# A change to a kernel

A Trainium2 kernel in raw Bass. Each change is traced through the code before it is run; then its result is given, and at the end why.

## The inputs

From the reference program:

~~~python
kernel_name = 'mk_gnn_preln_d1_gnn_r8_7db78e'
~~~

The reference program's inputs, by name, type and shape:

~~~text
x: float32 [6250, 64]
src: int32 [200000]
dst: int32 [200000]
edge_attr_64: float32 [200000, 64]
L0_gnn_Wq: float32 [3, 64, 64]
L0_gnn_bq: float32 [3, 64]
L0_gnn_Wk: float32 [3, 64, 64]
L0_gnn_bk: float32 [3, 64]
L0_gnn_Wv: float32 [3, 64, 64]
L0_gnn_bv: float32 [3, 64]
L0_gnn_We: float32 [3, 64, 64]
L0_gnn_Ws: float32 [3, 64, 64]
L0_gnn_bs: float32 [3, 64]
L0_gnn_ln_gamma: float32 [2, 64]
L0_gnn_ln_beta: float32 [2, 64]
~~~

## The kernel

This version passes the check below. Parts that the changes do not touch are left out, as marked.

~~~python
from contextlib import ExitStack
import numpy as np
import concourse.bass as bass
from concourse import mybir
F32 = mybir.dt.float32
I32 = mybir.dt.int32
ALU = mybir.AluOpType
ACT = mybir.ActivationFunctionType
AX = mybir.AxisListType.X
N, E, D, LAYERS = 6250, 200000, 64, 3
P = 128
EPS = 1e-5
BLOCKS = -(-N // P)
# ... lines 14 to 25 stand in the diff
NG = 7
GROUPS = BLOCKS // NG
# ... lines 28 to 35 stand in the diff
            return ctx.enter_context(nc.sbuf_tensor(name, shape, dt))
        def sem(name):
            return ctx.enter_context(nc.semaphore(name))
        iota_i = sb("iota_i", [P, STEPS], I32)
        iota_row = sb("iota_row", [P, STEPS])
# ... lines 41 to 103 stand in the diff
        work = sb("work", [P, BLOCKS, D])
        stat = sb("stat", [P, BLOCKS])
        spread = sb("spread", [P, BLOCKS])
        deviation = sb("deviation", [P, BLOCKS])
        inverse = sb("inverse", [P, BLOCKS])
# ... lines 109 to 116 stand in the diff
        wk_sb = sb("wk_sb", [D, ZW])
        wv_sb = sb("wv_sb", [2 * D, D])
        ws_sb = sb("ws_sb", [HW, D])
        wqk = sb("wqk", [D + 1, ZW])
        gamma_sb = sb("gamma_sb", [P, D])
        beta_sb = sb("beta_sb", [P, D])
        bank = [ctx.enter_context(nc.psum_tensor(f"bank{i}", [P, 512], F32)) for i in range(8)]
        dst_row, alpha_row = bank[0], bank[1]
# ... lines 125 to 168 stand in the diff
                sp.dma_start(wk_sb[:, :], w_keys[bass.ds(l, 1), :, :].rearrange("o a b -> (o a) b")).then_inc(weights_in, 16)
            def load_out_weights(l):
                sp.dma_start(wv_sb[:, :], w_values[bass.ds(l, 1), :, :].rearrange("o a b -> (o a) b")).then_inc(s_w, 16)
                sp.dma_start(ws_sb[:, :], w_skip[bass.ds(l, 1), :, :].rearrange("o a b -> (o a) b")).then_inc(s_w, 16)
            def load_norm(l):
                sp.dma_start(gamma_sb[:, :], gamma[bass.ds(l, 1), :].partition_broadcast(P)).then_inc(s_norm, 16)
                sp.dma_start(beta_sb[:, :], beta[bass.ds(l, 1), :].partition_broadcast(P)).then_inc(s_norm, 16)
            def store_h(l):
                sp.wait_ge(h_ready, l + 1)
                sp.dma_start(node_view(h_table), hx[:, :, 0:D]).then_inc(h_stored, 16)
                sp.wait_ge(qq_ready, (l + 1) * GROUPS)
# ... lines 180 to 215 stand in the diff
                load_out_weights(l)
                load_norm(l)
                sp.wait_ge(wqk_ready, l + 1)
                sp.sem_inc(passed_sp, 1)
                load_weights(l + 1)
                edge_phase(l)
# ... lines 222 to 224 left out
            sp.wait_ge(out_ready, 1)
            whole = N // P
            sp.dma_start(out[0:whole * P, :].rearrange("(b p) d -> p b d", p=P), work[:, 0:whole, :]).then_inc(s_out, 16)
            sp.dma_start(out[whole * P:N, :], work[0:N - whole * P, whole, :]).then_inc(s_out, 16)
            sp.wait_ge(s_out, 32)
        @block.gpsimd
# ... lines 231 to 253 stand in the diff
            return t.rearrange("p (o d) -> p o d", o=1).broadcast_to([P, BLOCKS, t.shape[1]])
        @block.vector
        def _(dve):
            V = nc.vector
            def chain(name, base=0):
                n = [0]
                def step(instruction):
                    n[0] += 1
# ... lines 262 to 337 stand in the diff
                did(V.tensor_scalar(spread[:, :], stat[:, :], 1.0 / D, None, ALU.mult))
                did(V.tensor_tensor(work[:, :, :], src, spread_over(spread[:, :], D), ALU.subtract))
                did(V.tensor_tensor(new[:, :, :], work[:, :, :], work[:, :, :], ALU.mult))
                did(V.tensor_reduce(stat[:, :], new[:, :, :], AX, ALU.add))
                V.tensor_scalar(spread[:, :], stat[:, :], 1.0 / D, EPS, ALU.mult, ALU.add).then_inc(variance_ready, 1)
                dve.wait_ge(deviation_ready, n + 1)
# ... lines 344 to 353 left out
                return finish
            def keep_qq(n):
                with dve.Fori(0, GROUPS) as g:
                    dve.wait_ge(qq_done, n * GROUPS + g + 1)
                    for k, i in enumerate(range(0, NG, 3)):
                        m = min(3, NG - i)
# ... lines 360 to 384 stand in the diff
                dve.wait_ge(barred_ready, g + 1)
                dve.wait_ge(alpha_row_ready, g + 1)
                dve.sem_inc(passed_dve, 1)
                V.tensor_tensor_reduce(masked[:, u % 2, :], alpha_row[:, 0:C], barred[:, u % 2, :], 1.0, LOW, ALU.add, ALU.max,
                                       max_step[:, u:u + 1]).then_inc(max_step_ready, 1)
                dve.wait_ge(less_before_ready, g + 1)
# ... lines 391 to 430 stand in the diff
                V.reciprocal(inverse[:, :], stat[:, :]).then_inc(weights_ready, 1)
                dve.wait_ge(weights_ready, l + 1)
                dve.sem_inc(passed_dve, 1)
                with dve.Fori(0, GROUPS) as g:
                    V.tensor_tensor(mean_g[:, :, :], u_all[:, bass.ds(g * NG, NG), 0:2 * D],
                                    spread_over(inverse[:, bass.ds(g * NG, NG)], 2 * D), ALU.mult).then_inc(mean_ready, 1)
# ... lines 437 to 452 left out
            did = chain(last_dve)
# ... lines 454 to 462 left out
        def _(act):
            A = nc.scalar
            def barred_of(g, u):
                act.wait_ge(at_node_ready, g + 1)
                A.activation(barred[:, u % 2, :], at_node[:, u % 2, :], ACT.Copy, bias=LOW, scale=-LOW)\
                    .then_inc(barred_ready, 1)
            def step(g, u, ahead=True):
                act.wait_ge(less_now_ready, g + 2)
                A.activation(prob_row[:, u % 2, :], masked[:, u % 2, :], ACT.Exp, bias=less_now[:, u:u + 1])\
                    .then_inc(prob_row_ready, 1)
# ... lines 473 to 490 stand in the diff
                A.activation(wqk[:, :], bank[7][0:D + 1, 0:ZW], ACT.Copy, scale=float(D) ** -0.5).then_inc(wqk_ready, 1)
                with act.Fori(0, GROUPS) as g:
                    A.activation(hx_g[:, :, 0:D + 1], hx[:, bass.ds(g * NG, NG), 0:D + 1], ACT.Copy).then_inc(hx_g_ready, 1)
                    act.wait_ge(qt_done, n * GROUPS + g + 1)
                    A.activation(ht[0:D + 1, 0:4, :], bank[0][0:D + 1, :].rearrange("p (i n) -> p i n", n=P), ACT.Copy)
                    A.activation(ht[0:D + 1, 4:NG, :], bank[1][0:D + 1, 0:(NG - 4) * P].rearrange("p (i n) -> p i n", n=P),
# ... lines 497 to 519 left out
            outputs(LAYERS - 1)
            act.wait_ge(shifted_ready, 1)
            A.activation(exps[:, :, :], work[:, :, :], ACT.Exp).then_inc(exp_ready, 1)
            act.wait_ge(sum_ready, 1)
            A.activation(deviation[:, :], spread[:, :], ACT.Ln).then_inc(log_ready, 1)
# ... lines 525 to 595 stand in the diff
                pe.wait_ge(wqk_ready, n + 1)
                pe.sem_inc(passed_pe, 1)
                with pe.Fori(0, GROUPS) as g:
                    pe.wait_ge(hx_g_ready, n * GROUPS + g + 1)
                    for i in range(NG):
                        last = T.transpose(bank[i // 4][0:D + 1, (i % 4) * P:(i % 4 + 1) * P],
# ... lines 602 to 604 left out
                    for i in range(NG):
                        last = product(bank[2 + i // 3][:, (i % 3) * ZW:(i % 3 + 1) * ZW], ht[0:D + 1, i, :], wqk[:, :])
                    last.then_inc(qq_done, 1)
                    pe.wait_ge(qq_ready, n * GROUPS + g + 1)
            def outputs(l):
                pe.wait_ge(s_w, (l + 1) * 32)
                pe.sem_inc(passed_pe, 1)
                with pe.Fori(0, GROUPS) as g:
                    pe.wait_ge(mean_ready, l * GROUPS + g + 1)
                    for i in range(NG):
                        last = T.transpose(bank[i // 4][:, (i % 4) * P:(i % 4 + 1) * P],
# ... lines 616 to 618 left out
                    for i in range(NG):
                        last = T.transpose(bank[2 + i // 4][0:HW, (i % 4) * P:(i % 4 + 1) * P],
# ... lines 621 to 624 left out
                    for i in range(NG):
                        product(bank[4][:, i * D:(i + 1) * D], zt[:, i, :], wv_sb[:, :], True, False)
                        last = product(bank[4][:, i * D:(i + 1) * D], ht[:, i, :], ws_sb[:, :], False, True)
# ... lines 628 to 636 left out
def kernel(x, src, dst, edge_attr_64, L0_gnn_Wq, L0_gnn_bq, L0_gnn_Wk, L0_gnn_bk, L0_gnn_Wv, L0_gnn_bv, L0_gnn_We,
# ... lines 638 to 641 left out
    src, dst, edge_attr = np.asarray(src), np.asarray(dst), np.asarray(edge_attr_64)
    wq, wk, wv, we, ws = map(np.asarray, (L0_gnn_Wq, L0_gnn_Wk, L0_gnn_Wv, L0_gnn_We, L0_gnn_Ws))
    bq, bk, bv, bs = (np.asarray(b)[:, None, :] for b in (L0_gnn_bq, L0_gnn_bk, L0_gnn_bv, L0_gnn_bs))
    def turned(a):
        return a.transpose(0, 2, 1)
    dst_padded = np.concatenate([dst, np.full(EPAD - E, FAR, dst.dtype)])
# ... lines 648 to 655 stand in the diff
        "w_values": np.concatenate([wv, we], axis=1),
        "w_skip": np.concatenate([ws, bs, bv], axis=1),
        "gamma": np.asarray(L0_gnn_ln_gamma),
        "beta": np.asarray(L0_gnn_ln_beta),
    }
# ... lines 661 to 665 left out
~~~

## The check

Each version is built for the chip and then run in the instruction-level simulator with its race detector on. The run must end, and the outputs must be finite and agree with the reference within bounds. A version can fail by a data race, a semaphore race, a deadlock, NaN or inf, wrong values, a read of memory that it has not written, or a refusal by the build. The simulator fills memory that was never written with NaN and refuses most reads of bytes that still belong to an earlier tile.

## Change 1, to the kernel above

~~~diff
--- before.py
+++ after.py
@@ -14,12 +14,17 @@
 NPAD = BLOCKS * P
 TILES = 4
 C = TILES * P
-LOG_C = C.bit_length() - 1
-SLOTS = 4
-STEPS = -(-(E // C + BLOCKS) // SLOTS) * SLOTS
-ROUNDS = STEPS // SLOTS
-SAMPLE = 32
-EPAD = P * BLOCKS * SAMPLE
+CHUNKS = 392
+SLOTS = 8
+ROUNDS = CHUNKS // SLOTS
+EPAD = CHUNKS * C
+ROWS = EPAD // P
+ROW_BLOCKS = -(-ROWS // P)
+CHUNK_BLOCKS = -(-CHUNKS // P)
+ROW_GROUPS = -(-ROW_BLOCKS // 4)
+STEPS = CHUNKS + BLOCKS - 1
+BODY = 4
+LATE = 4
 FAR = 1 << 20
 ZW = 2 * D + 1
 HW = D + 2
@@ -28,8 +33,8 @@
 LOW = -1e30
 NORM_OPS, MEAN_OPS = 7, 1
 LOWER = -1e35
-assert EPAD >= E + C and GROUPS * NG == BLOCKS
-def program(nc, x, ends, dst_rows, edge_attr, wq_t, w_keys, w_values, w_skip, gamma, beta, out):
+assert EPAD >= E and CHUNKS % SLOTS == 0 and STEPS % BODY == 0 and GROUPS * NG == BLOCKS
+def program(nc, x, src_rows, dst_rows, dst_last, edge_attr, wq_t, w_keys, w_values, w_skip, gamma, beta, out):
     h_table = nc.dram_tensor("h_table", (NPAD, D), F32).ap()
     with ExitStack() as ctx:
         def sb(name, shape, dt=F32):
@@ -41,63 +46,36 @@
         iota_pi = sb("iota_pi", [P, 1], I32)
         iota_p = sb("iota_p", [P, 1])
         ident = sb("ident", [P, P])
-        ones = sb("ones", [P, 1])
-        dst_all = sb("dst_all", [P, BLOCKS * SAMPLE], I32)
-        below = sb("below", [P, BLOCKS + 1, BLOCKS])
-        limits = sb("limits", [P, BLOCKS + 1])
-        limit_p = sb("limit_p", [P, 1])
-        coarse = sb("coarse", [P, BLOCKS + 1])
-        row_f = sb("row_f", [P, 1])
-        row_i = sb("row_i", [P, 1], I32)
-        window = sb("window", [P, SAMPLE], I32)
-        fine = sb("fine", [P, SAMPLE])
-        fine_n = sb("fine_n", [P, 1])
-        start_col = sb("start_col", [P, 1])
-        shift_a = sb("shift_a", [P, P])
-        shift_b = sb("shift_b", [P, P])
-        next_less = sb("next_less", [P, P])
-        less_prev = sb("less_prev", [P, P])
-        earlier = sb("earlier", [P, P])
-        n_edges = sb("n_edges", [P, 1])
-        end_col = sb("end_col", [P, 1])
-        end_step = sb("end_step", [P, 1])
-        n_i = sb("n_i", [P, 1], I32)
-        n_shifted = sb("n_shifted", [P, 1], I32)
-        n_steps = sb("n_steps", [P, 1])
-        first_step = sb("first_step", [P, 1])
-        base = sb("base", [P, 1])
-        base_step = sb("base_step", [P, 1])
-        begun = sb("begun", [P, STEPS])
-        left_f = sb("left_f", [1, STEPS])
-        left_i = sb("left_i", [1, STEPS], I32)
-        left_t = sb("left_t", [1, STEPS], I32)
-        left_n = sb("left_n", [1, STEPS])
-        step_tiles = sb("step_tiles", [1, STEPS], I32)
-        is_later = sb("is_later", [P, P])
-        at_f = sb("at_f", [1, STEPS])
-        at_c = sb("at_c", [1, STEPS])
-        step_edge = sb("step_edge", [1, STEPS], I32)
-        step_block = sb("step_block", [1, STEPS], I32)
+        rows_f = sb("rows_f", [P, 2, ROW_BLOCKS, P])
+        dst_f = sb("dst_f", [P, ROW_BLOCKS * P])
+        src_i = sb("src_i", [P, ROW_BLOCKS * P], I32)
+        last_i = sb("last_i", [P, CHUNK_BLOCKS], I32)
+        last_b = sb("last_b", [P, CHUNK_BLOCKS], I32)
+        last_f = sb("last_f", [P, CHUNK_BLOCKS])
+        chunk_i = sb("chunk_i", [P, CHUNK_BLOCKS], I32)
+        chunk_f = sb("chunk_f", [P, CHUNK_BLOCKS])
+        steps_to = sb("steps_to", [P, CHUNK_BLOCKS])
+        ones_pp = sb("ones_pp", [P, P])
+        at_chunk = sb("at_chunk", [P, STEPS])
+        step_chunk = sb("step_chunk", [1, STEPS], I32)
+        chunk_steps = sb("chunk_steps", [1, CHUNK_BLOCKS * P], I32)
         node_0 = sb("node_0", [P, STEPS])
         same = sb("same", [P, STEPS])
         cap = sb("cap", [P, STEPS])
-        pair = sb("pair", [P, SLOTS, TILES * 2], I32)
+        index = sb("index", [P, SLOTS, TILES], I32)
         z = sb("z", [P, SLOTS, TILES, ZW])
-        instead = sb("instead", [1, SLOTS * TILES], I32)
-        qq = sb("qq", [P, SLOTS, ZW])
-        rel = sb("rel", [P, SLOTS, TILES])
-        alpha = sb("alpha", [P, SLOTS, TILES])
+        rel = sb("rel", [P, BODY, TILES])
+        alpha = sb("alpha", [P, BODY, TILES])
         at_node = sb("at_node", [P, 2, C])
         barred = sb("barred", [P, 2, C])
         masked = sb("masked", [P, 2, C])
         prob_row = sb("prob_row", [P, 2, C])
         weigh = sb("weigh", [P, 2, TILES, P])
         scratch_z = sb("scratch_z", [P, TILES, ZW])
-        less_before = sb("less_before", [P, SLOTS])
-        max_step = sb("max_step", [P, SLOTS])
-        less_now = sb("less_now", [P, SLOTS])
-        rescale = sb("rescale", [P, SLOTS])
-        total = sb("total", [P, SLOTS, ZW])
+        less_before = sb("less_before", [P, BODY])
+        max_step = sb("max_step", [P, BODY])
+        less_now = sb("less_now", [P, BODY])
+        rescale = sb("rescale", [P, BODY])
         x_in = sb("x_in", [P, BLOCKS, D])
         hx = sb("hx", [P, BLOCKS, HW])
         new = sb("new", [P, BLOCKS, D])
@@ -109,8 +87,11 @@
         u_all = sb("u_all", [P, BLOCKS, ZW])
         mean_g = sb("mean_g", [P, NG, 2 * D])
         hx_g = sb("hx_g", [P, NG, HW])
-        exps = sb("exps", [P, BLOCKS, D])
+        exps = u_all[:, :, 0:D]
         qq_all = sb("qq_all", [P, BLOCKS, ZW])
+        rows_i = qq_all[:, :, :].rearrange("p b d -> p (b d)")[:, 0:2 * ROW_BLOCKS * P].bitcast(I32)\
+            .rearrange("p (k b e) -> p k b e", k=2, e=P)
+        over = work[:, :, :].rearrange("p b d -> p (b d)")[:, 0:CHUNK_BLOCKS * STEPS].rearrange("p (k s) -> p k s", s=STEPS)
         zt = sb("zt", [P, NG, P])
         ht = sb("ht", [HW, NG, P])
         wq_sb = sb("wq_sb", [D, D + 1])
@@ -125,44 +106,51 @@
         q_edge = [bank[2], bank[3]]
         sums = bank[4]
         weigh_t = bank[5]
-        s_x, s_dst, s_w, s_norm, weights_in = map(sem, (
-            "s_x", "s_dst", "s_w", "s_norm", "weights_in"))
-        s_iota, prep_dve, prep_dve2, coarse_ready, pe_prep = map(sem, (
-            "s_iota", "prep_dve", "prep_dve2", "coarse_ready", "pe_prep"))
-        row_ready, s_window, start_ready, n_steps_ready, base_ready = map(sem, (
-            "row_ready", "s_window", "start_ready", "n_steps_ready", "base_ready"))
-        begun_ready, base_step_ready, s_table, rel_ready, dst_row_ready = map(sem, (
-            "begun_ready", "base_step_ready", "s_table", "rel_ready", "dst_row_ready"))
-        at_node_ready, barred_ready, q_edge_ready, alpha_ready, alpha_row_ready = map(sem, (
-            "at_node_ready", "barred_ready", "q_edge_ready", "alpha_ready", "alpha_row_ready"))
-        max_step_ready, less_before_ready, less_now_ready, prob_row_ready, weigh_t_ready = map(sem, (
-            "max_step_ready", "less_before_ready", "less_now_ready", "prob_row_ready", "weigh_t_ready"))
-        tiles_ready, end_ready, end_step_ready, rescale_ready, weigh_ready = map(sem, (
-            "tiles_ready", "end_ready", "end_step_ready", "rescale_ready", "weigh_ready"))
-        sums_ready, total_ready, total_kept, norm_dve, variance_ready = map(sem, (
-            "sums_ready", "total_ready", "total_kept", "norm_dve", "variance_ready"))
-        deviation_ready, h_ready, h_stored, wqk_done, wqk_ready = map(sem, (
-            "deviation_ready", "h_ready", "h_stored", "wqk_done", "wqk_ready"))
-        qt_done, qt_ready, qq_done, qq_ready, mean_dve = map(sem, (
-            "qt_done", "qt_ready", "qq_done", "qq_ready", "mean_dve"))
-        mean_ready, weights_ready, hx_g_ready, hx_h_ready, zt_done = map(sem, (
-            "mean_ready", "weights_ready", "hx_g_ready", "hx_h_ready", "zt_done"))
-        zt_ready, ht_done, ht_ready, new_done, new_ready = map(sem, (
-            "zt_ready", "ht_done", "ht_ready", "new_done", "new_ready"))
-        last_dve, shifted_ready, exp_ready, sum_ready, log_ready = map(sem, (
-            "last_dve", "shifted_ready", "exp_ready", "sum_ready", "log_ready"))
-        out_ready, s_out = map(sem, (
-            "out_ready", "s_out"))
-        pair_loaded = [sem(f"pair_loaded{u}") for u in range(SLOTS)]
+        s_x, s_rows, s_last, rows_ready, rows_turned = map(sem, (
+            "s_x", "s_rows", "s_last", "rows_ready", "rows_turned"))
+        rows_kept, over_ready, steps_turned, table_dve, index_ready = map(sem, (
+            "rows_kept", "over_ready", "steps_turned", "table_dve", "index_ready"))
+        slot_free, chunk_ready, s_w, s_norm, weights_in = map(sem, (
+            "slot_free", "chunk_ready", "s_w", "s_norm", "weights_in"))
+        s_iota, prep_dve, pe_prep, s_table, rel_ready = map(sem, (
+            "s_iota", "prep_dve", "pe_prep", "s_table", "rel_ready"))
+        dst_row_ready, at_node_ready, barred_ready, q_edge_ready, alpha_ready = map(sem, (
+            "dst_row_ready", "at_node_ready", "barred_ready", "q_edge_ready", "alpha_ready"))
+        alpha_row_ready, max_step_ready, less_before_ready, less_now_ready, prob_row_ready = map(sem, (
+            "alpha_row_ready", "max_step_ready", "less_before_ready", "less_now_ready", "prob_row_ready"))
+        weigh_t_ready, rescale_ready, weigh_ready, sums_ready, total_ready = map(sem, (
+            "weigh_t_ready", "rescale_ready", "weigh_ready", "sums_ready", "total_ready"))
+        norm_dve, variance_ready, deviation_ready, h_ready, h_stored = map(sem, (
+            "norm_dve", "variance_ready", "deviation_ready", "h_ready", "h_stored"))
+        wqk_done, wqk_ready, qt_done, qt_ready, qq_done = map(sem, (
+            "wqk_done", "wqk_ready", "qt_done", "qt_ready", "qq_done"))
+        qq_ready, mean_dve, mean_ready, weights_ready, hx_g_ready = map(sem, (
+            "qq_ready", "mean_dve", "mean_ready", "weights_ready", "hx_g_ready"))
+        hx_h_ready, zt_done, zt_ready, ht_done, ht_ready = map(sem, (
+            "hx_h_ready", "zt_done", "zt_ready", "ht_done", "ht_ready"))
+        new_done, new_ready, last_dve, shifted_ready, exp_ready = map(sem, (
+            "new_done", "new_ready", "last_dve", "shifted_ready", "exp_ready"))
+        sum_ready, log_ready, out_ready, s_out = map(sem, (
+            "sum_ready", "log_ready", "out_ready", "s_out"))
         edge_loaded = [sem(f"edge_loaded{u}") for u in range(SLOTS)]
         h_loaded = [sem(f"h_loaded{u}") for u in range(SLOTS)]
         passed_sp, passed_pool, passed_dve, passed_pe = map(sem, ("passed_sp", "passed_pool", "passed_dve", "passed_pe"))
         block = ctx.enter_context(nc.Block())
+        def block_of(s, c):
+            return (s - c).with_bounds(min_val=0, max_val=BLOCKS - 1)
         def node_view(t):
             return t.rearrange("(b p) d -> p b d", p=P)
         @block.sync
         def _(sp):
-            sp.dma_start(dst_all[:, :], dst_rows.rearrange("(p k) c -> p (k c)", p=P)).then_inc(s_dst, 16)
+            whole = ROWS // P
+            for k, rows in enumerate((dst_rows, src_rows)):
+                sp.dma_start(rows_i[:, k, 0:whole, :], rows[0:whole * P, :].rearrange("(b p) e -> p b e", p=P)).then_inc(s_rows, 16)
+                sp.dma_start(rows_i[0:ROWS - whole * P, k, whole, :], rows[whole * P:ROWS, :]).then_inc(s_rows, 16)
+            whole = CHUNKS // P
+            sp.wait_ge(s_last, 1)
+            sp.dma_start(last_i[:, 0:whole], dst_last[0:whole * P, :].rearrange("(k p) o -> p (k o)", p=P),
+                         allow_slow_non_contiguous=True).then_inc(s_last, 16)
+            sp.dma_start(last_i[0:CHUNKS - whole * P, whole:whole + 1], dst_last[whole * P:CHUNKS, :]).then_inc(s_last, 16)
             sp.dma_start(x_in[:, :, :], node_view(x)).then_inc(s_x, 16)
             def load_weights(l):
                 sp.dma_start(wq_sb[:, :], wq_t[bass.ds(l, 1), :, :].rearrange("o a b -> (o a) b")).then_inc(weights_in, 16)
@@ -180,36 +168,31 @@
                 sp.sem_inc(passed_sp, 1)
                 sp.wait_ge(h_stored, (l + 1) * 16)
                 sp.sem_inc(passed_sp, 1)
-            def load_step(s, u):
-                at = sp.value_load(step_edge[0:1, bass.ds(s, 1)], min_val=0, max_val=E)
-                b = sp.value_load(step_block[0:1, bass.ds(s, 1)], min_val=0, max_val=BLOCKS - 1)
-                sp.dma_start(pair[:, u, :].rearrange("p (k o) -> p k o", o=2), ends[bass.ds(at, C), :].rearrange("(k p) o -> p k o", p=P))\
-                    .then_inc(pair_loaded[u], 16)
-                sp.dma_start(z[:, u, :, D:2 * D], edge_attr[bass.ds(at, C), :].rearrange("(k p) d -> p k d", p=P))\
+            def load_chunk(l, c, u):
+                sp.sem_inc(slot_free, 1)
+                sp.dma_start(z[:, u, :, D:2 * D], edge_attr[bass.ds(c * C, C), :].rearrange("(k p) d -> p k d", p=P))\
                     .then_inc(edge_loaded[u], 16)
-                sp.dma_start(qq[:, u, :], qq_all[:, bass.ds(b, 1), :].rearrange("p o d -> p (o d)"))\
-                    .then_inc(edge_loaded[u], 16)
-            def keep_total(l, s, u):
-                b = sp.value_load(step_block[0:1, bass.ds(s, 1)], min_val=0, max_val=BLOCKS - 1)
-                sp.wait_ge(total_ready, l * STEPS + s + 2)
-                sp.wait_ge(total_kept, (l * STEPS + s + SLOTS) * 16)
-                sp.dma_start(u_all[:, bass.ds(b, 1), :].rearrange("p o d -> p (o d)"), total[:, u, :])\
-                    .then_inc(total_kept, 16)
+            def tell_chunk(n, u):
+                sp.wait_ge(edge_loaded[u], n * 16)
+                sp.sem_inc(passed_sp, 1)
+                sp.wait_ge(h_loaded[u], n * 16 * TILES)
+                sp.sem_inc(chunk_ready, 1)
             def edge_phase(l):
                 for u in range(SLOTS):
-                    load_step(u, u)
+                    load_chunk(l, u, u)
+                for u in range(SLOTS - LATE):
+                    tell_chunk(l * ROUNDS + 1, u)
                 with sp.Fori(0, ROUNDS - 1) as r:
                     for u in range(SLOTS):
-                        s = r * SLOTS + u
-                        keep_total(l, s, u)
-                        load_step(s + SLOTS, u)
-                for u in range(SLOTS):
-                    s = STEPS - SLOTS + u
-                    keep_total(l, s, u)
+                        c = r * SLOTS + u
+                        steps = sp.value_load(chunk_steps[0:1, bass.ds(c, 1)], min_val=1, max_val=STEPS)
+                        sp.wait_ge(sums_ready, l * STEPS + steps)
+                        load_chunk(l, c + SLOTS, u)
+                        late = u + SLOTS - LATE
+                        tell_chunk(l * ROUNDS + r + 1 + late // SLOTS, late % SLOTS)
+                for u in range(SLOTS - LATE, SLOTS):
+                    tell_chunk((l + 1) * ROUNDS, u)
             load_weights(0)
-            sp.wait_ge(total_ready, 1)
-            for u in range(SLOTS):
-                sp.dma_start(u_all[:, u, :], total[:, u, :]).then_inc(total_kept, 16)
             sp.wait_ge(s_table, 1)
             store_h(0)
             with sp.Fori(0, LAYERS - 1) as l:
@@ -231,23 +214,20 @@
         def _(pool):
             pool.iota(iota_i[:, :], [[1, STEPS]], base=0, channel_multiplier=0).then_inc(s_iota, 1)
             pool.iota(iota_pi[:, :], [[0, 1]], base=0, channel_multiplier=1).then_inc(s_iota, 1)
-            pool.wait_ge(row_ready, 1)
-            pool.indirect_dma_start(window[0:BLOCKS + 1, :], None, dst_rows[:, :],
-                                    bass.IndirectOffsetOnAxis(ap=row_i[0:BLOCKS + 1, 0:1], axis=0)).then_inc(s_window, 16)
-            pool.wait_ge(tiles_ready, 1)
+            pool.iota(chunk_i[:, :], [[P, CHUNK_BLOCKS]], base=0, channel_multiplier=1).then_inc(s_iota, 1)
+            pool.wait_ge(rows_kept, 2 * ROW_GROUPS)
             with pool.Fori(0, LAYERS) as l, pool.Fori(0, ROUNDS) as r:
+                pool.tensor_copy(index[:, :, :], src_i[:, bass.ds(r * SLOTS * TILES, SLOTS * TILES)]
+                                 .rearrange("p (u j) -> p u j", u=SLOTS)).then_inc(index_ready, 1)
+                pool.wait_ge(index_ready, l * ROUNDS + r + 1)
+                pool.sem_inc(passed_pool, 1)
                 for u in range(SLOTS):
-                    pool.wait_ge(pair_loaded[u], (l * ROUNDS + r + 1) * 16)
+                    pool.wait_ge(slot_free, l * CHUNKS + r * SLOTS + u + 1)
                     pool.sem_inc(passed_pool, 1)
-                    tiles = pool.value_load(step_tiles[0:1, bass.ds(r * SLOTS + u, 1)], min_val=0, max_val=TILES)
                     for j in range(TILES):
-                        with pool.If(tiles > j):
-                            pool.indirect_dma_start(z[:, u, j, 0:D], None, h_table[:, :],
-                                                    bass.IndirectOffsetOnAxis(ap=pair[:, u, 2 * j:2 * j + 1], axis=0))\
-                                .then_inc(h_loaded[u], 16)
-                        with pool.Else():
-                            pool.dma_start(instead[0:1, u * TILES + j:u * TILES + j + 1], pair[0:1, u, 0:1])\
-                                .then_inc(h_loaded[u], 16)
+                        pool.indirect_dma_start(z[:, u, j, 0:D], None, h_table[:, :],
+                                                bass.IndirectOffsetOnAxis(ap=index[:, u, j:j + 1], axis=0))\
+                            .then_inc(h_loaded[u], 16)
         def spread_over(t, n):
             return t.rearrange("p (b o) -> p b o", o=1).broadcast_to([t.shape[0], t.shape[1], n])
         def per_block(t):
@@ -262,76 +242,46 @@
                     instruction.then_inc(name, 1)
                     dve.wait_ge(name, base + n[0])
                 return step
-            B1 = BLOCKS + 1
             did = chain(prep_dve)
-            V.memset(z[:, :, :, :], 1.0)
+            V.memset(last_i[:, :], FAR).then_inc(s_last, 1)
+            V.memset(z[:, :, :, 2 * D:ZW], 1.0)
             V.memset(hx[:, :, D:HW], 1.0)
-            V.memset(total[:, :, :], 0.0).then_inc(total_ready, 1)
+            V.memset(u_all[:, :, :], 0.0).then_inc(total_ready, 1)
             V.memset(less_now[:, :], -LOW).then_inc(less_now_ready, 1)
-            V.memset(ones[:, :], 1.0)
-            dve.wait_ge(s_iota, 2)
+            V.memset(ones_pp[:, :], 1.0)
+            dve.wait_ge(s_iota, 3)
             V.tensor_copy(iota_row[:, :], iota_i[:, :])
+            V.tensor_copy(chunk_f[:, :], chunk_i[:, :])
             did(V.tensor_copy(iota_p[:, :], iota_pi[:, :]))
-            V.tensor_scalar(limits[:, :], iota_row[:, 0:B1], float(P), None, ALU.mult)
-            V.tensor_scalar(limit_p[:, :], iota_p[:, :], float(P), None, ALU.mult)
-            V.tensor_scalar(shift_a[:, :], iota_row[:, 0:P], 1.0, None, ALU.add)
-            V.tensor_scalar(shift_b[:, :], iota_row[:, 0:P], -1.0, None, ALU.add)
-            V.tensor_scalar(earlier[:, :], iota_row[:, 0:P], iota_p[:, 0:1], None, ALU.is_gt)
-            did(V.tensor_scalar(ident[:, :], iota_row[:, 0:P], iota_p[:, 0:1], None, ALU.is_equal))
-            V.tensor_scalar(next_less[:, :], shift_a[:, :], iota_p[:, 0:1], None, ALU.is_equal)
-            V.tensor_scalar(less_prev[:, :], shift_b[:, :], iota_p[:, 0:1], None, ALU.is_equal)
-            did(V.tensor_scalar(is_later[:, :], iota_p[:, 0:1].broadcast_to([P, P]), 0.0, float(P), ALU.is_gt, ALU.mult))
-            V.tensor_tensor(next_less[:, :], next_less[:, :], ident[:, :], ALU.subtract)
-            V.tensor_tensor(less_prev[:, :], ident[:, :], less_prev[:, :], ALU.subtract)
-            dve.wait_ge(s_dst, 16)
-            samples = dst_all[:, :].rearrange("p (m c) -> p c m", c=SAMPLE)[:, 0:1, :]
-            did(V.tensor_tensor(below[:, :, :], samples.broadcast_to([P, B1, BLOCKS]),
-                                spread_over(limits[:, :], BLOCKS), ALU.is_lt))
-            V.tensor_reduce(coarse[:, :], below[:, :, :], AX, ALU.add).then_inc(coarse_ready, 1)
-            dve.wait_ge(pe_prep, 1)
-            did(V.tensor_scalar(row_f[0:B1, :], bank[0][0:B1, 0:1], -1.0, 0.0, ALU.add, ALU.max))
-            V.tensor_copy(row_i[0:B1, :], row_f[0:B1, :]).then_inc(row_ready, 1)
-            dve.wait_ge(s_window, 16)
-            did(V.tensor_scalar(fine[0:B1, :], window[0:B1, :], limit_p[0:B1, 0:1], None, ALU.is_lt))
-            did(V.tensor_reduce(fine_n[0:B1, :], fine[0:B1, :], AX, ALU.add))
-            V.scalar_tensor_tensor(start_col[0:B1, :], row_f[0:B1, :], float(SAMPLE), fine_n[0:B1, :],
-                                   ALU.mult, ALU.add).then_inc(start_ready, 1)
-            dve.wait_ge(pe_prep, 2)
-            did(V.tensor_scalar(n_edges[0:BLOCKS, :], bank[1][0:BLOCKS, 0:1], float(C - 1), None, ALU.add))
-            did(V.tensor_copy(n_i[0:BLOCKS, :], n_edges[0:BLOCKS, :]))
-            did(V.tensor_scalar(n_shifted[0:BLOCKS, :], n_i[0:BLOCKS, :], LOG_C, None, ALU.arith_shift_right))
-            V.tensor_scalar(n_steps[0:BLOCKS, :], n_shifted[0:BLOCKS, :], 1.0, None, ALU.max).then_inc(n_steps_ready, 1)
-            dve.wait_ge(pe_prep, 3)
-            did(V.tensor_copy(first_step[0:BLOCKS, :], bank[2][0:BLOCKS, 0:1]))
-            V.scalar_tensor_tensor(base[0:BLOCKS, :], first_step[0:BLOCKS, :], -float(C), start_col[0:BLOCKS, :],
-                                   ALU.mult, ALU.add).then_inc(base_ready, 1)
-            V.tensor_tensor(end_col[0:BLOCKS, :], n_edges[0:BLOCKS, :], start_col[0:BLOCKS, :], ALU.add).then_inc(end_ready, 1)
-            V.tensor_scalar(begun[0:BLOCKS, :], iota_row[0:BLOCKS, :], first_step[0:BLOCKS, 0:1], None,
-                            ALU.is_ge).then_inc(begun_ready, 1)
-            dve.wait_ge(pe_prep, 4)
-            V.tensor_copy(base_step[0:BLOCKS, :], bank[3][0:BLOCKS, 0:1]).then_inc(base_step_ready, 1)
-            V.tensor_scalar(at_c[:, :], iota_row[0:1, :], float(C), None, ALU.mult).then_inc(prep_dve2, 1)
-            dve.wait_ge(pe_prep, 5)
-            V.tensor_copy(end_step[0:BLOCKS, :], bank[6][0:BLOCKS, 0:1]).then_inc(end_step_ready, 1)
-            dve.wait_ge(pe_prep, 6)
-            dve.wait_ge(prep_dve2, 1)
-            did(V.tensor_tensor(at_f[:, :], bank[4][0:1, 0:STEPS], at_c[:, :], ALU.add))
-            did(V.tensor_scalar(at_c[:, :], at_f[:, :], float(E), None, ALU.min))
-            V.tensor_copy(step_edge[:, :], at_c[:, :])
-            dve.wait_ge(pe_prep, 7)
-            did(V.tensor_copy(node_0[:, :], bank[5][:, 0:STEPS]))
-            did(V.tensor_scalar(at_f[:, :], node_0[0:1, :], 1.0 / P, None, ALU.mult))
-            V.tensor_copy(step_block[:, :], at_f[:, :]).then_inc(s_table, 1)
+            V.tensor_scalar(ident[:, :], iota_row[:, 0:P], iota_p[:, 0:1], None, ALU.is_equal)
+            whole = ROWS // P
+            dve.wait_ge(s_rows, 64)
+            V.memset(rows_f[:, :, whole, :], 0.0).then_inc(table_dve, 1)
+            V.tensor_copy(rows_f[:, :, 0:whole, :], rows_i[:, :, 0:whole, :])
+            dve.wait_ge(table_dve, 1)
+            V.tensor_copy(rows_f[0:ROWS - whole * P, :, whole, :], rows_i[0:ROWS - whole * P, :, whole, :]).then_inc(rows_ready, 1)
+            dve.wait_ge(s_last, 33)
+            did(V.tensor_scalar(last_b[:, :], last_i[:, :], P.bit_length() - 1, None, ALU.arith_shift_right))
+            did(V.tensor_scalar(last_f[:, :], last_b[:, :], float(BLOCKS - 1), 1.0, ALU.min, ALU.add))
+            did(V.tensor_tensor(steps_to[:, :], last_f[:, :], chunk_f[:, :], ALU.add))
+            for k in range(CHUNK_BLOCKS):
+                last = V.tensor_scalar(over[:, k, :], iota_row[:, :], steps_to[:, k:k + 1], None, ALU.is_ge)
+            last.then_inc(over_ready, 1)
+            dve.wait_ge(steps_turned, 1)
+            did(V.tensor_copy(at_chunk[:, :], bank[7][:, 0:STEPS]))
+            V.tensor_copy(step_chunk[:, :], at_chunk[0:1, :])
+            V.tensor_copy(chunk_steps[:, :], bank[6][0:1, 0:CHUNK_BLOCKS * P]).then_inc(s_table, 1)
+            did(V.tensor_tensor(same[:, :], iota_row[:, :], at_chunk[:, :], ALU.subtract))
+            did(V.tensor_scalar(node_0[:, :], same[:, :], float(P), None, ALU.mult))
             did(V.tensor_tensor(same[:, 1:STEPS], node_0[:, 1:STEPS], node_0[:, 0:STEPS - 1], ALU.is_equal))
             V.memset(cap[:, 0:1], -LOWER)
             did(V.tensor_scalar(cap[:, 1:STEPS], same[:, 1:STEPS], 2 * LOWER, -LOWER, ALU.mult, ALU.add))
-            dve.wait_ge(pe_prep, 8)
-            did(V.tensor_tensor(left_f[:, :], bank[6][0:1, 0:STEPS], at_c[:, :], ALU.subtract))
-            did(V.tensor_scalar(left_n[:, :], left_f[:, :], float(P - C), None, ALU.add))
-            did(V.tensor_copy(left_i[:, :], left_n[:, :]))
-            did(V.tensor_scalar(left_t[:, :], left_i[:, :], P.bit_length() - 1, None, ALU.arith_shift_right))
-            did(V.tensor_scalar(left_f[:, :], left_t[:, :], 0.0, float(TILES), ALU.max, ALU.min))
-            V.tensor_copy(step_tiles[:, :], left_f[:, :]).then_inc(tiles_ready, 1)
+            for k, kept in enumerate((dst_f, src_i)):
+                for b in range(ROW_GROUPS):
+                    m = min(4, ROW_BLOCKS - 4 * b) * P
+                    dve.wait_ge(rows_turned, k * ROW_GROUPS + b + 1)
+                    V.tensor_copy(kept[:, 4 * b * P:4 * b * P + m], bank[b % 4][:, 0:m]).then_inc(rows_kept, 1)
+            dve.wait_ge(rows_kept, 2 * ROW_GROUPS)
             def norm(n, norms_done, src, finish):
                 did = chain(norm_dve, norms_done)
                 did(V.tensor_reduce(stat[:, :], src, AX, ALU.add))
@@ -360,25 +310,27 @@
                         last = V.tensor_copy(qq_all[:, bass.ds(g * NG + i, m), :],
                                              bank[2 + k][:, 0:m * ZW].rearrange("p (i d) -> p i d", i=m))
                     last.then_inc(qq_ready, 1)
-            def rel_of(l, r, s, u):
-                dve.wait_ge(pair_loaded[u], (l * ROUNDS + r + 1) * 16)
-                dst = pair[:, u, :].rearrange("p (j c) -> p j c", c=2)[:, :, 1]
-                V.tensor_scalar(rel[:, u, :], dst, node_0[:, bass.ds(s, 1)], None, ALU.subtract).then_inc(rel_ready, 1)
+            def chunk_of(s):
+                return dve.value_load(step_chunk[0:1, bass.ds(s, 1)], min_val=0, max_val=CHUNKS - 1)
+            def rel_of(s, u, c):
+                V.tensor_scalar(rel[:, u, :], dst_f[:, bass.ds(c * TILES, TILES)], node_0[:, bass.ds(s, 1)], None,
+                                ALU.subtract).then_inc(rel_ready, 1)
             def at_node_of(l, s, u):
                 dve.wait_ge(dst_row_ready, l * STEPS + s + 1)
                 V.tensor_scalar(at_node[:, u % 2, :], dst_row[:, 0:C], iota_p[:, 0:1], None, ALU.is_equal)\
                     .then_inc(at_node_ready, 1)
-            def alpha_of(l, r, s, u):
-                dve.wait_ge(edge_loaded[u], (l * ROUNDS + r + 1) * 32)
-                dve.wait_ge(h_loaded[u], (l * ROUNDS + r + 1) * 16 * TILES)
+            def alpha_of(l, s, u, c):
+                dve.wait_ge(chunk_ready, l * CHUNKS + c + 1)
+                slot = c % SLOTS
                 for j in range(TILES):
                     if j % 2 == 0:
                         dve.wait_ge(q_edge_ready, (l * STEPS + s) * TILES + j + 2)
-                    last = V.tensor_tensor_reduce(scratch_z[:, j, :], q_edge[j // 2][:, (j % 2) * 256:(j % 2) * 256 + ZW], z[:, u, j, :],
-                                                  1.0, 0.0, ALU.mult, ALU.add, alpha[:, u, j:j + 1])
+                    last = V.scalar_tensor_tensor(scratch_z[:, j, :], q_edge[j // 2][:, (j % 2) * 256:(j % 2) * 256 + ZW], 1.0,
+                                                  z[:, bass.ds(slot, 1), j, :].rearrange("p o d -> p (o d)"),
+                                                  ALU.mult, ALU.mult, accum_out=alpha[:, u, j:j + 1])
                 last.then_inc(alpha_ready, 1)
             def maximum_of(l, s, u):
-                g, before = l * STEPS + s, (u - 1) % SLOTS
+                g, before = l * STEPS + s, (u - 1) % BODY
                 dve.wait_ge(less_now_ready, g + 1)
                 V.tensor_scalar(less_before[:, u:u + 1], less_now[:, before:before + 1], cap[:, bass.ds(s, 1)], None, ALU.max)\
                     .then_inc(less_before_ready, 1)
@@ -391,40 +343,45 @@
                 dve.wait_ge(max_step_ready, g + 1)
                 V.scalar_tensor_tensor(less_now[:, u:u + 1], max_step[:, u:u + 1], -1.0, less_before[:, u:u + 1],
                                        ALU.mult, ALU.min).then_inc(less_now_ready, 1)
-            def total_of(l, s, u):
+            def total_of(l, s, u, c):
                 g = l * STEPS + s
-                dve.wait_ge(total_kept, (g + 1) * 16)
+                b = block_of(s, c)
+                block_sums = u_all[:, bass.ds(b, 1), :].rearrange("p o d -> p (o d)")
                 dve.wait_ge(rescale_ready, g + 1)
+                dve.sem_inc(passed_dve, 1)
                 dve.wait_ge(total_ready, g + 1)
                 dve.wait_ge(sums_ready, g + 1)
-                V.scalar_tensor_tensor(total[:, u, :], total[:, (u - 1) % SLOTS, :], rescale[:, u:u + 1], sums[:, 0:ZW],
+                V.scalar_tensor_tensor(block_sums, block_sums, rescale[:, u:u + 1], sums[:, 0:ZW],
                                        ALU.mult, ALU.add).then_inc(total_ready, 1)
-            def step(l, r, s, u, rel2=True, ahead=True, total1=True):
-                v, w = (u + 1) % SLOTS, (u + 2) % SLOTS
+            def step(l, s, u, chunk, rel2=True, ahead=True, total1=True):
                 if rel2:
-                    rel_of(l, r + (u + 2) // SLOTS, s + 2, w)
+                    rel_of(s + 2, (u + 2) % BODY, chunk[2])
                 maximum_of(l, s, u)
                 if ahead:
-                    at_node_of(l, s + 1, v)
+                    at_node_of(l, s + 1, (u + 1) % BODY)
                 if total1:
-                    total_of(l, s - 1, (u - 1) % SLOTS)
+                    total_of(l, s - 1, (u - 1) % BODY, chunk[-1])
                 if ahead:
-                    alpha_of(l, r + (u + 1) // SLOTS, s + 1, v)
+                    alpha_of(l, s + 1, (u + 1) % BODY, chunk[1])
             def edge_phase(l):
-                rel_of(l, 0, 0, 0)
-                rel_of(l, 0, 1, 1)
+                chunk = {i: chunk_of(i) for i in (0, 1, 2)}
+                rel_of(0, 0, chunk[0])
+                rel_of(1, 1, chunk[1])
                 at_node_of(l, 0, 0)
-                alpha_of(l, 0, 0, 0)
-                step(l, 0, 0, 0, total1=False)
-                with dve.Fori(0, ROUNDS - 1) as r:
-                    for i in range(1, SLOTS + 1):
-                        step(l, r + i // SLOTS, r * SLOTS + i, i % SLOTS)
-                for u in range(1, SLOTS):
-                    step(l, ROUNDS - 1, STEPS - SLOTS + u, u, rel2=u < SLOTS - 2, ahead=u < SLOTS - 1)
-                total_of(l, STEPS - 1, SLOTS - 1)
+                alpha_of(l, 0, 0, chunk[0])
+                step(l, 0, 0, chunk, total1=False)
+                with dve.Fori(0, STEPS // BODY - 1) as r:
+                    for i in range(1, BODY + 1):
+                        s = r * BODY + i
+                        step(l, s, i % BODY, {i: chunk_of(s + i) for i in (-1, 1, 2)})
+                for u in range(1, BODY):
+                    s = STEPS - BODY + u
+                    near = {i: chunk_of(s + i) for i in (-1, 1, 2) if s + i < STEPS}
+                    step(l, s, u, near, rel2=u < BODY - 2, ahead=u < BODY - 1)
+                total_of(l, STEPS - 1, BODY - 1, chunk_of(STEPS - 1))
             def outputs(l):
                 did = chain(mean_dve, l * MEAN_OPS)
-                dve.wait_ge(total_kept, ((l + 1) * STEPS + SLOTS) * 16)
+                dve.wait_ge(total_ready, (l + 1) * STEPS + 1)
                 weight = u_all[:, :, 2 * D:ZW].rearrange("p b o -> p (b o)")
                 V.tensor_scalar(hx[:, :, D + 1:HW].rearrange("p b o -> p (b o)"), weight, 0.0, None, ALU.is_gt)
                 did(V.tensor_scalar(stat[:, :], weight, 1e-30, None, ALU.max))
@@ -473,18 +430,18 @@
                 A.activation(rescale[:, u:u + 1], less_before[:, u:u + 1], ACT.Exp, bias=less_now[:, u:u + 1], scale=-1.0)\
                     .then_inc(rescale_ready, 1)
                 if ahead:
-                    barred_of(g + 1, (u + 1) % SLOTS)
+                    barred_of(g + 1, (u + 1) % BODY)
                 act.wait_ge(weigh_t_ready, g + 1)
                 A.activation(weigh[:, u % 2, :, :], weigh_t[:, 0:C].rearrange("p (j n) -> p j n", n=P), ACT.Copy)\
                     .then_inc(weigh_ready, 1)
             def edge_phase(l):
                 barred_of(l * STEPS, 0)
                 step(l * STEPS, 0)
-                with act.Fori(0, ROUNDS - 1) as r:
-                    for i in range(1, SLOTS + 1):
-                        step(l * STEPS + r * SLOTS + i, i % SLOTS)
-                for u in range(1, SLOTS):
-                    step(l * STEPS + STEPS - SLOTS + u, u, u < SLOTS - 1)
+                with act.Fori(0, STEPS // BODY - 1) as r:
+                    for i in range(1, BODY + 1):
+                        step(l * STEPS + r * BODY + i, i % BODY)
+                for u in range(1, BODY):
+                    step(l * STEPS + STEPS - BODY + u, u, u < BODY - 1)
             def make_qq(n):
                 act.wait_ge(h_ready, n + 1)
                 act.wait_ge(wqk_done, n + 1)
@@ -525,71 +482,77 @@
         @block.tensor
         def _(pe):
             T = nc.tensor
-            B1 = BLOCKS + 1
             def product(out, left, right, start=True, stop=True):
                 return T.matmul(out, left, right, start=start, stop=stop)
-            pe.wait_ge(coarse_ready, 1)
-            product(bank[0][0:B1, 0:1], coarse[:, :], ones[:, :]).then_inc(pe_prep, 1)
-            pe.wait_ge(start_ready, 1)
-            product(bank[1][0:BLOCKS, 0:1], next_less[0:B1, 0:BLOCKS], start_col[0:B1, :]).then_inc(pe_prep, 1)
-            pe.wait_ge(n_steps_ready, 1)
-            product(bank[2][0:BLOCKS, 0:1], earlier[0:BLOCKS, 0:BLOCKS], n_steps[0:BLOCKS, :]).then_inc(pe_prep, 1)
-            pe.wait_ge(base_ready, 1)
-            product(bank[3][0:BLOCKS, 0:1], less_prev[0:BLOCKS, 0:BLOCKS], base[0:BLOCKS, :]).then_inc(pe_prep, 1)
-            pe.wait_ge(end_ready, 1)
-            product(bank[6][0:BLOCKS, 0:1], less_prev[0:BLOCKS, 0:BLOCKS], end_col[0:BLOCKS, :]).then_inc(pe_prep, 1)
-            pe.wait_ge(base_step_ready, 1)
-            pe.wait_ge(begun_ready, 1)
-            product(bank[4][0:1, 0:STEPS], base_step[0:BLOCKS, :], begun[0:BLOCKS, :]).then_inc(pe_prep, 1)
-            product(bank[5][:, 0:STEPS], is_later[0:BLOCKS, :], begun[0:BLOCKS, :]).then_inc(pe_prep, 1)
-            pe.wait_ge(end_step_ready, 1)
-            product(bank[6][0:1, 0:STEPS], end_step[0:BLOCKS, :], begun[0:BLOCKS, :]).then_inc(pe_prep, 1)
+            pe.wait_ge(over_ready, 1)
+            for k in range(CHUNK_BLOCKS):
+                product(bank[6][0:1, k * P:(k + 1) * P], steps_to[:, k:k + 1], ident[:, :])
+            for k in range(CHUNK_BLOCKS):
+                last = product(bank[7][:, 0:STEPS], ones_pp[:, :], over[:, k, :], k == 0, k == CHUNK_BLOCKS - 1)
+            last.then_inc(steps_turned, 1)
+            for k in range(2):
+                for b in range(ROW_GROUPS):
+                    if k:
+                        pe.wait_ge(rows_kept, b + 1)
+                    for i in range(4 * b, min(4 * b + 4, ROW_BLOCKS)):
+                        last = T.transpose(bank[b % 4][:, (i % 4) * P:(i % 4 + 1) * P], rows_f[:, k, i, :], ident[:, :])
+                    last.then_inc(rows_turned, 1)
+            pe.wait_ge(rows_kept, 2 * ROW_GROUPS)
+            def chunk_of(s):
+                return pe.value_load(step_chunk[0:1, bass.ds(s, 1)], min_val=0, max_val=CHUNKS - 1)
             def dst_row_of(g, u):
                 pe.wait_ge(rel_ready, g + 1)
                 for j in range(TILES):
                     last = T.transpose(dst_row[:, j * P:(j + 1) * P], rel[:, u, j:j + 1].broadcast_to([P, P]), ident[:, :])
                 last.then_inc(dst_row_ready, 1)
-            def q_edge_of(l, r, g, u):
+            def q_edge_of(g, u, b):
                 pe.wait_ge(at_node_ready, g + 1)
-                pe.wait_ge(edge_loaded[u], (l * ROUNDS + r + 1) * 32)
+                pe.sem_inc(passed_pe, 1)
                 for j in range(TILES):
-                    product(q_edge[j // 2][:, (j % 2) * 256:(j % 2) * 256 + ZW],
-                            at_node[:, u % 2, j * P:(j + 1) * P], qq[:, u, :]).then_inc(q_edge_ready, 1)
+                    product(q_edge[j // 2][:, (j % 2) * 256:(j % 2) * 256 + ZW], at_node[:, u % 2, j * P:(j + 1) * P],
+                            qq_all[:, bass.ds(b, 1), :].rearrange("p o d -> p (o d)")).then_inc(q_edge_ready, 1)
             def alpha_row_of(g, u):
                 pe.wait_ge(alpha_ready, g + 1)
                 for j in range(TILES):
                     last = T.transpose(alpha_row[:, j * P:(j + 1) * P], alpha[:, u, j:j + 1].broadcast_to([P, P]), ident[:, :])
                 last.then_inc(alpha_row_ready, 1)
-            def sums_of(g, u):
+            def sums_of(g, u, c):
                 pe.wait_ge(weigh_ready, g + 1)
+                slot = c % SLOTS
                 for j in range(TILES):
-                    last = product(sums[:, 0:ZW], weigh[:, u % 2, j, :], z[:, u, j, :], j == 0, j == TILES - 1)
+                    last = product(sums[:, 0:ZW], weigh[:, u % 2, j, :],
+                                   z[:, bass.ds(slot, 1), j, :].rearrange("p o d -> p (o d)"), j == 0, j == TILES - 1)
                 last.then_inc(sums_ready, 1)
-            def step(l, r, s, u, dst_row2=True, ahead=True, sums1=True):
+            def step(l, s, u, chunk, dst_row2=True, ahead=True, sums1=True):
                 g = l * STEPS + s
                 alpha_row_of(g, u)
                 if sums1:
-                    sums_of(g - 1, (u - 1) % SLOTS)
+                    sums_of(g - 1, (u - 1) % BODY, chunk[-1])
                 if ahead:
-                    q_edge_of(l, r + (u + 1) // SLOTS, g + 1, (u + 1) % SLOTS)
+                    q_edge_of(g + 1, (u + 1) % BODY, block_of(s + 1, chunk[1]))
                 pe.wait_ge(prob_row_ready, g + 1)
                 for j in range(TILES):
                     last = T.transpose(weigh_t[:, j * P:(j + 1) * P], prob_row[:, u % 2, j * P:(j + 1) * P], ident[:, :])
                 last.then_inc(weigh_t_ready, 1)
                 if dst_row2:
-                    dst_row_of(g + 2, (u + 2) % SLOTS)
+                    dst_row_of(g + 2, (u + 2) % BODY)
             def edge_phase(l):
+                chunk = {i: chunk_of(i) for i in (0, 1)}
                 dst_row_of(l * STEPS, 0)
-                q_edge_of(l, 0, l * STEPS, 0)
+                q_edge_of(l * STEPS, 0, 0)
                 dst_row_of(l * STEPS + 1, 1)
-                step(l, 0, 0, 0, sums1=False)
-                with pe.Fori(0, ROUNDS - 1) as r:
-                    for i in range(1, SLOTS + 1):
-                        step(l, r + i // SLOTS, r * SLOTS + i, i % SLOTS)
-                for u in range(1, SLOTS):
-                    step(l, ROUNDS - 1, STEPS - SLOTS + u, u, dst_row2=u < SLOTS - 2, ahead=u < SLOTS - 1)
+                step(l, 0, 0, chunk, sums1=False)
+                with pe.Fori(0, STEPS // BODY - 1) as r:
+                    for i in range(1, BODY + 1):
+                        s = r * BODY + i
+                        step(l, s, i % BODY, {i: chunk_of(s + i) for i in (-1, 1)})
+                for u in range(1, BODY):
+                    s = STEPS - BODY + u
+                    step(l, s, u, {i: chunk_of(s + i) for i in (-1, 1) if s + i < STEPS}, dst_row2=u < BODY - 2, ahead=u < BODY - 1)
+                chunk = chunk_of(STEPS - 1)
                 pe.wait_ge(total_ready, (l + 1) * STEPS)
-                sums_of(l * STEPS + STEPS - 1, SLOTS - 1)
+                pe.sem_inc(passed_pe, 1)
+                sums_of(l * STEPS + STEPS - 1, BODY - 1, chunk)
             def make_qq(n):
                 pe.wait_ge(weights_in, (n + 1) * 32)
                 product(bank[7][0:D + 1, 0:ZW], wq_sb[:, :], wk_sb[:, :]).then_inc(wqk_done, 1)
@@ -648,8 +611,9 @@
     src_padded = np.concatenate([src, np.zeros(EPAD - E, src.dtype)])
     laid = {
         "x": np.concatenate([np.asarray(x), np.zeros((NPAD - N, D), np.float32)]),
-        "ends": np.stack([src_padded, dst_padded], axis=1),
-        "dst_rows": dst_padded.reshape(-1, SAMPLE),
+        "src_rows": src_padded.reshape(ROWS, P),
+        "dst_rows": dst_padded.reshape(ROWS, P),
+        "dst_last": dst_padded[C - 1::C, None],
         "edge_attr": np.concatenate([edge_attr, np.zeros((EPAD - E, D), np.float32)]),
         "wq_t": np.concatenate([turned(wq), turned(bq)], axis=2),
         "w_keys": np.concatenate([turned(wk), turned(we), turned(bk)], axis=2),
~~~

### Trace

1. Hunks in order.
- Constants: CHUNKS=392, SLOTS=8, ROUNDS=49, EPAD=200704, ROWS=1568, ROW_BLOCKS=13, CHUNK_BLOCKS=4, ROW_GROUPS=4, STEPS=440, BODY=4.
- Buffers: the search tables go. `rows_f`, `dst_f`, `src_i`, `last_*`, `steps_to`, `step_chunk`, `chunk_steps` and `index` come; `z` has 8 slots; `exps`, `rows_i` and `over` alias `u_all`, `qq_all` and `work`.
- Semaphores: `slot_free`, `chunk_ready`, `rows_*`, `s_last`, `index_ready` and others come; `pair_loaded` and `total_kept` go.
- SP: row loads, `load_chunk`, `tell_chunk`.
- Pool: index copy, unconditional gathers.
- DVE: new preparation, dynamic slots, sums kept in `u_all`.
- ACT: loop counts only. PE: preparation in banks 0-3, 6, 7; dynamic `z` and `qq_all`.
- Host: `src_rows`, `dst_rows`, `dst_last`.

2. Step table. `steps_to` = min(last>>7, 48)+1+c. For c=391 the last entry is FAR, giving 49+391=440=STEPS. Padding entries 392..511 hold FAR from the memset and give at least 441. `over` is `iota >= steps_to`, summed over 4 products in bank 7, so step s gets the number of finished chunks, at most 391. Block s-c then stays within 0..48. Step 0 has chunk 0 and block 0, which fits the `q_edge_of(l * STEPS, 0, 0)` call.

3. `s_last`: the memset adds 1, SP waits for 1, and two DMAs add 32; DVE waits for 33. No smaller mix reaches 33. The second DMA covers rows 384..391 into `last_i[0:8, 3:4]`.

4. Row tables. `s_rows` gets 4×16=64. The tail is 32 rows of block 12; `rows_f[:, :, whole, :]` is zeroed first, with `table_dve` waited for before the partial copy. Does PE read `rows_f` too early, since nothing waits on `rows_ready`? PE waits on `over_ready`, incremented by a later DVE instruction; the Trainium skill's PSUM page calls the VectorE queue strict FIFO, and DVE had also passed `did` waits on instructions after the row copies. The row copies lie behind that increment.

5. Transposes: groups of 4, 4, 4, 1 in banks 0..3. For k=1, `pe.wait_ge(rows_kept, b + 1)` follows the k=0 copy out of the same bank. DVE waits for `rows_turned` 1..8. Column r of `dst_f` is tile r, so `c * TILES` selects chunk c; `src_i` gives 32 columns per round, matching [P,8,4].

6. Aliases. `rows_i` needs 3328 of 6321 words; `over` needs 1760 of 3136. `qq_all` is rewritten by DVE after it read `rows_i`; `work` is rewritten after `steps_turned`, when PE has read `over`. `exps` overwrites `u_all` after `shifted_ready`, which follows the last layer's mean and transposes. Space shrinks: roughly 41 KB of growth against 54 KB removed.

7. SP loop. Before iteration c, chunks 0..c+3 have been told. The wait is for the sums of chunk c's last step. On PE those come after `alpha_row_of` of the next step, which may need chunk c+1; that is told. Tell counts: 4+48·8+4=392. At r=0, u=4 gives late=8, n=l·49+2, slot 0, whose load was issued at u=0. Last: slots 4..7 with n=(l+1)·49. No cycle appears.

8. `z` reuse. Pool's wait for `slot_free` l·392+8r+u+1 follows SP's `sums_ready` wait, so the alpha and sums reads have ended. h_table gathers follow the `h_stored` wait through the same increment. `h_loaded` 64n and `edge_loaded` 16n are full counts, and no next load of a slot is issued before its tell. The memset writes only column 128, outside both DMA ranges.

9. `u_all` sums. `total_ready` starts at 1 and rises by one per step, so each read waits for the previous write. At a block's first step `cap` is 1e35, so rescale is exp(at most 1e30−1e35)=0, clearing stale but finite sums of an earlier layer. A step with no edges for a node has masked about −1e30; once the node has a real maximum the probability is 0, and what was summed before that is cleared by the rescale of 0 at the step that brings the real maximum.

10. Indices at the ends. DVE's loop reaches s=436 and looks at 438; the tail covers 437..439 with `near` holding only existing steps; u=3 asks for −1 alone. PE is the same. `sums` in bank 4 is rewritten only after `alpha_ready` of the next step, which DVE issues behind the older total. Before the last `sums_of`, PE waits for `total_ready` (l+1)·440.

11. `index` is single. Does round r+1's `pool.tensor_copy(index...)` overwrite entries that round r's gathers still need? The read-after-write side has `index_ready`. For the write-after-read side, no semaphore covers round r's gathers: the `slot_free` waits cover only round r−1. What remains is Pool's queue. The DMA page says Q7 cores generate SWDGE descriptors, so the index values are consumed by Pool in its own instruction, ahead of the later copy. The GPSIMD page warns that consecutive Pool instructions are no barrier between cores; its stated hazard is the opposite direction. If the detector holds the offset read open until the DMA completes, this is a race; the printed lines do not settle that.

12. `scalar_tensor_tensor` with `accum_out`: one PSUM and one SBUF tensor input, which the PSUM rule allows. Its accumulation must be a sum. The Trainium skill does not say which operation the accumulator uses here. A product would make alpha wrong. The `tensor_tensor_reduce` it replaces named add explicitly.

13. Weighing. Counts, slots, aliases and waits agree throughout. The riskiest new access is the rewrite of `index` behind gathers in flight, closed only by Pool's in-order issue and its own descriptor generation; a data race there is the leading failure, with the accumulator's operation second. The forecast leans narrowly to a pass.

Verdict before the run: it passes the check (chance of passing: 57 in 100).

### Result

The version failed with a data race.

~~~text
RaceCondition: Single-core race (core 0)
WRITE(index) without proper synchronization with prior op READ(index) that updates h_loaded0 to 16, but this WRITE only waited on h_loaded0 >= 0.
Prior Instruction I-831 :  PL DMACopy out=[dt.float32@z_set:[[4128, 128], [1, 64]]] in=[dt.float32@h_table_set:[[64, 6272], [1, 64]], dt.int32@index_set:[[32, 128], [1, 1]], R[Pool_last_index_829]] queue=qPoolDynamic mode=Copy oob_is_err=True cce_op=AluOpType.bypass single_packet=False ant_dge_precooked=False  update:S[h_loaded0]+=16
Current Instruction I-804 :  PL TensorCopy out=[dt.int32@index_set:[[32, 128], [1, 32]]] in=[dt.int32@src_i_set:R[Pool_tmp_811][[1664, 128], [1, 32]]]  update:S[index_ready]++1
~~~

## Trying a fix

Step 11 found this fault. The WRITE is the next round's `pool.tensor_copy` into `index`; the READ is the offset operand of the gather that brings `h_loaded0` to 16. The copy waited only for `h_loaded0 >= 0`, so Pool must await the previous round's gathers on all eight slots.

~~~diff
--- before.py
+++ after.py
@@ -218,4 +218,7 @@
             pool.wait_ge(rows_kept, 2 * ROW_GROUPS)
             with pool.Fori(0, LAYERS) as l, pool.Fori(0, ROUNDS) as r:
+                for u in range(SLOTS):
+                    pool.wait_ge(h_loaded[u], (l * ROUNDS + r) * 16 * TILES)
+                    pool.sem_inc(passed_pool, 1)
                 pool.tensor_copy(index[:, :, :], src_i[:, bass.ds(r * SLOTS * TILES, SLOTS * TILES)]
                                  .rearrange("p (u j) -> p u j", u=SLOTS)).then_inc(index_ready, 1)
~~~

Before round r of layer l each `h_loaded[u]` has received exactly (l·49+r)·64 from gathers already issued, so the waits need nothing from the coming round and add no cycle. Later increments follow the copy and its `index_ready` wait. No space is added. The risk left is a fault hidden behind this one, chiefly the accumulator operation of `scalar_tensor_tensor` or another ordering in the new step loop. Chance of passing: 77 in 100.

The patched version passed the check.

The run bears out the missing order: eight full-count waits end it, and the outputs agree, so the accumulator risk in the forecast did not show in the simulator. The patch cures the fault; it was not run on a chip. It gives up the overlap of one round's gathers with the next round's index copy and gathers, which now wait for all eight slots. The try's "has received exactly" is too strong: the count (l·49+r)·64 is what the gathers already issued bring each semaphore to, and it may not have arrived when Pool reaches the wait. The `passed_pool` increments after the waits were not tested apart.

## Why change 1 failed

The deciding rule is the one in the message: the offset read lasts until the gather's semaphore increment, and issue on one queue does not close it. Before the change, SP refilled `pair[:, u, :]` only after `total_ready`, which lay behind DVE's `h_loaded[u]` wait for that step.

On a chip harm is likely, not run: the skill pages say that a pair of Q7 cores generates descriptors and that consecutive Pool instructions are no barrier, so other cores may begin the copy.

The trace in hindsight. Step 11 reached the exact pair, then steps 11 and 13 let it close on "Pool's in-order issue and its own descriptor generation". That assumed that the offsets are consumed before the next Pool instruction. The GPSIMD page's statement that nothing synchronises the cores is not confined to stale reads, so setting it aside as "the opposite direction" was unsound. The printed code showed `.then_inc(h_loaded[u], 16)` as the gather's only completion signal, and before round 1's copy no Pool wait that carries it. Step 13's statement that the "waits agree throughout" is therefore false.

Step 11's "cover only round r−1" is false as well. In later rounds `slot_free` at 8r+8 in the first layer implies tells through chunk 8r+2, so slots 0 to 2 of round r are covered and slots 3 to 7 are open; in round 0 no slot is covered.

Step 8's statement that Pool's `slot_free` wait follows SP's `sums_ready` wait is false for round 0 of each layer: those eight increments come from the `load_chunk` calls before SP's loop. In the first layer no step had read the slots yet. In later layers the order of the last eight chunks' reads before those loads has to come from the waits in `store_h`, and part of that chain is in left-out lines. The patched version keeps these lines and passed.

Step 4 closed `rows_f` partly on strict FIFO, which is issue order. The patched version leaves those lines as they were and passed. Step 12's doubt about `accum_out` is answered for the simulator: the patched version keeps that instruction, and its outputs agree.

To carry over. When one index buffer is refilled in a loop of indirect DMAs, require the refilling engine to be ordered, directly or through a chain, by waits or an explicit drain of Pool, after the completion of every gather that read the bytes; follow that chain through the prologue as well as a middle trip, and do not accept issue order on Pool's queue.
